# A change to a kernel

A Trainium2 kernel in Tile for eight cores. Each change is traced through the code before it is run; then its result is given, and at the end why.

## The inputs

From the reference program:

~~~python
kernel_name = 'mk_sandwich_d1_jaxref_r8_e9c993'
~~~

The reference program's inputs, by name, type and shape, before any split over the cores:

~~~text
L0_attn_x: bfloat16 [16, 512, 128]
L0_attn_wq_lat: bfloat16 [128, 32]
L0_attn_wk_lat: bfloat16 [128, 32]
L0_attn_wv_lat: bfloat16 [128, 32]
L0_attn_wq_heads: bfloat16 [32, 128]
L0_attn_wk_heads: bfloat16 [32, 128]
L0_attn_wv_heads: bfloat16 [32, 128]
L0_attn_w_proj: bfloat16 [128, 128]
L0_attn_b_proj: bfloat16 [128]
L0_ffn_Ws1: bfloat16 [128, 512]
L0_ffn_bs1: bfloat16 [512]
L0_ffn_Ws2: bfloat16 [256, 128]
L0_ffn_bs2: bfloat16 [128]
L0_ffn_We1: bfloat16 [12, 128, 768]
L0_ffn_be1: bfloat16 [12, 768]
L0_ffn_We2: bfloat16 [12, 384, 128]
L0_ffn_be2: bfloat16 [12, 128]
L0_ffn_Wr: bfloat16 [128, 12]
L0_ffn_br: bfloat16 [12]
~~~

## The kernel

This version passes the check below.

~~~python
import concourse.bass as bass
import concourse.tile as tile
from concourse import mybir
BF = mybir.dt.bfloat16
F16 = mybir.dt.float16
F32 = mybir.dt.float32
U32 = mybir.dt.uint32
ACTF = mybir.ActivationFunctionType
ALU = mybir.AluOpType
def input_shard_spec():
    return {"L0_attn_x": (("core_a", "core_b", "hbm"), None, None)}
def kernel(tc, ins, outs):
    nc = tc.nc
    out = outs[0]
    V, G, S, T = nc.vector, nc.gpsimd, nc.scalar, nc.tensor
    SC = 1.0 / (8.0 ** 0.5)
    EPS = 1e-5
    with tc.sbuf_pool(name="const", bufs=1) as cp, tc.sbuf_pool(name="work", bufs=2) as wp, \
            tc.sbuf_pool(name="pp", bufs=5) as ppool, \
            tc.psum_pool(name="ps_s", bufs=2) as ps_s, tc.psum_pool(name="ps_y", bufs=1) as ps_y, \
            tc.psum_pool(name="ps_m", bufs=2) as ps_m:
        x = cp.tile([128, 8, 128], BF, name="x")
        for b in range(2):
            nc.sync.dma_start(out=x[:, 4 * b:4 * b + 4, :], in_=ins["L0_attn_x"][b, :, :].rearrange("(t p) c -> p t c", p=128))
        lat = cp.tile([128, 96], BF, name="lat")
        hd = cp.tile([96, 384], BF, name="hd")
        G.memset(hd[:], 0.0)
        for i, n in enumerate("qkv"):
            nc.sync.dma_start(out=lat[:, 32 * i:32 * i + 32], in_=ins[f"L0_attn_w{n}_lat"][:, :])
            nc.sync.dma_start(out=hd[32 * i:32 * i + 32, 128 * i:128 * i + 128], in_=ins[f"L0_attn_w{n}_heads"][:, :])
        wproj = cp.tile([128, 128], BF, name="wproj")
        nc.sync.dma_start(out=wproj[:], in_=ins["L0_attn_w_proj"][:, :])
        rows = cp.tile([1, 128 + 128 + 12 + 1536], BF, name="rows")
        nc.sync.dma_start(out=rows[:, 0:128], in_=ins["L0_attn_b_proj"][:].rearrange("(o c) -> o c", o=1))
        nc.sync.dma_start(out=rows[:, 128:256], in_=ins["L0_ffn_bs2"][:].rearrange("(o c) -> o c", o=1))
        nc.sync.dma_start(out=rows[:, 256:268], in_=ins["L0_ffn_br"][:].rearrange("(o c) -> o c", o=1))
        nc.sync.dma_start(out=rows[:, 268:268 + 1536], in_=ins["L0_ffn_be2"][:, :].rearrange("(o e) c -> o (e c)", o=1))
        wr = cp.tile([128, 12], BF, name="wr")
        nc.sync.dma_start(out=wr[:], in_=ins["L0_ffn_Wr"][:, :])
        b1 = cp.tile([76, 128], BF, name="b1")
        nc.sync.dma_start(out=b1[0:72, :], in_=ins["L0_ffn_be1"][:, :].rearrange("e (c p) -> (e c) p", p=128))
        nc.sync.dma_start(out=b1[72:76, :], in_=ins["L0_ffn_bs1"][:].rearrange("(c p) -> c p", p=128))
        ws1 = cp.tile([128, 512], BF, name="ws1")
        nc.sync.dma_start(out=ws1[:], in_=ins["L0_ffn_Ws1"][:, :])
        ws2 = cp.tile([128, 2, 128], BF, name="ws2")
        nc.sync.dma_start(out=ws2[:], in_=ins["L0_ffn_Ws2"][:, :].rearrange("(k p) d -> p k d", p=128))
        we1 = cp.tile([128, 12, 768], BF, name="we1")
        we2 = cp.tile([128, 12, 3, 128], BF, name="we2")
        for e in range(0, 12, 3):
            nc.sync.dma_start(out=we1[:, e:e + 3, :], in_=ins["L0_ffn_We1"][e:e + 3, :, :].rearrange("e p h -> p e h"))
            nc.sync.dma_start(out=we2[:, e:e + 3, :, :], in_=ins["L0_ffn_We2"][e:e + 3, :, :].rearrange("e (k p) d -> p e k d", p=128))
        identb = cp.tile([128, 128], BF, name="identb")
        ident = cp.tile([128, 128], F16, name="ident")
        ones = cp.tile([128, 128], BF, name="ones")
        V.memset(ones[:], 1.0)
        G.affine_select(out=identb[:], in_=ones[:], pattern=[[1, 128]], compare_op=ALU.is_equal, fill=0.0, base=0, channel_multiplier=-1)
        V.tensor_copy(out=ident[:], in_=identb[:])
        onesj = cp.tile([128, 4, 32], BF, name="onesj")
        V.memset(onesj[:], 0.0)
        for j in range(4):
            V.memset(onesj[:, j, 8 * j:8 * j + 8], 1.0)
        mq = cp.tile([128, 4], F32, name="mq")
        V.tensor_reduce(out=mq[:], in_=identb[:].rearrange("p (i j d) -> p j i d", i=4, j=4), axis=mybir.AxisListType.XY, op=ALU.add)
        nhalf = cp.tile([128, 8], F32, name="nhalf")
        G.memset(nhalf[:], -0.5)
        iota12 = cp.tile([128, 12], F32, name="iota12")
        G.iota(iota12[:], pattern=[[1, 12]], base=0, channel_multiplier=0, allow_small_or_imprecise_dtypes=True)
        vp = []
        for b in range(2):
            t_ = cp.tile([128, 4, 16, 32], BF, name=f"vp{b}")
            G.memset(t_[:], 0.0)
            vp.append(t_)
        pt = ps_m.tile([96, 128], BF, name="pm", tag="m")
        T.transpose(pt[:], lat[:], identb[:])
        latT = cp.tile([96, 128], BF, name="latT")
        V.tensor_copy(out=latT[:], in_=pt[:])
        pw = ps_m.tile([128, 384], F32, name="pm", tag="m")
        T.matmul(pw[:], lhsT=latT[:], rhs=hd[:], start=True, stop=True)
        wqkv = cp.tile([128, 384], F16, name="wqkv")
        V.tensor_copy(out=wqkv[:], in_=pw[:])
        pb = ps_m.tile([128, 76], BF, name="pm", tag="m")
        T.transpose(pb[:], b1[:], identb[0:76, 0:76])
        bT = cp.tile([128, 76], F32, name="bT")
        V.tensor_copy(out=bT[:], in_=pb[:])
        def ln_stats(src, n, tag):
            st = wp.tile([128, n, 6], F32, name="st", tag="st" + tag)
            mv = wp.tile([128, n, 2], F32, name="mv", tag="mv" + tag)
            rs = wp.tile([128, n], F32, name="rs", tag="rs" + tag)
            for t in range(n):
                V.bn_stats(out=st[:, t, :], in_=src(t))
                V.bn_aggr(out=mv[:, t, :], in_=st[:, t, :])
            V.tensor_scalar(out=rs[:], in0=mv[:, :, 1], scalar1=EPS, scalar2=None, op0=ALU.add)
            G.tensor_tensor(out=rs[:], in0=rs[:], in1=nhalf[:, 0:n], op=ALU.pow)
            return mv, rs
        def normT(src, mv, rs, tag):
            xn = wp.tile([128, 4, 128], F16, name="xn", tag="xn" + tag)
            for t in range(4):
                V.tensor_scalar(out=xn[:, t, :], in0=src(t), scalar1=mv[:, t, 0:1], scalar2=rs[:, t:t + 1], op0=ALU.subtract, op1=ALU.mult)
            pT = ps_m.tile([128, 512], F16, name="pm", tag="m")
            for t in range(4):
                T.transpose(pT[:, 128 * t:128 * t + 128], xn[:, t, :], ident[:])
            xT = wp.tile([128, 512], F16, name="xT", tag="xT" + tag)
            V.tensor_copy(out=xT[:], in_=pT[:])
            return xn, xT
        mine = cp.tile([128, 8, 128], BF, name="mine")
        x1 = cp.tile([128, 8, 128], F32, name="x1")
        for b in range(2):
            mv, rs = ln_stats(lambda t: x[:, 4 * b + t, :], 4, "a")
            xn, xT = normT(lambda t: x[:, 4 * b + t, :], mv, rs, "a")
            pq = ps_m.tile([128, 512], F32, name="pm", tag="m")
            T.matmul(pq[:], lhsT=wqkv[:, 0:128], rhs=xT[:], start=True, stop=True)
            qT = wp.tile([128, 512], F16, name="qT")
            V.tensor_copy(out=qT[:], in_=pq[:])
            qm = wp.tile([128, 4, 512], F16, name="qm")
            for j in range(4):
                V.tensor_scalar(out=qm[:, j, :], in0=qT[:], scalar1=mq[:, j:j + 1], scalar2=None, op0=ALU.mult)
            pk = ps_m.tile([128, 512], F32, name="pm", tag="m")
            T.matmul(pk[:], lhsT=wqkv[:, 128:256], rhs=xT[:], start=True, stop=True)
            kT = wp.tile([128, 512], F16, name="kT")
            V.tensor_copy(out=kT[:], in_=pk[:])
            pv = ps_m.tile([128, 4, 128], F32, name="pm", tag="m")
            for t in range(4):
                T.matmul(pv[:, t, :], lhsT=xT[:, 128 * t:128 * t + 128], rhs=wqkv[:, 256:384], start=True, stop=True)
            pv5 = pv[:].rearrange("p t (i j d) -> p t i j d", i=4, j=4)
            for j in range(4):
                V.tensor_copy(out=vp[b][:, :, j::4, 8 * j:8 * j + 8], in_=pv5[:, :, :, j, :])
            Y = ps_y.tile([128, 512], F32, name="Y")
            D = ps_y.tile([128, 512], F32, name="D")
            groups = []
            for j in range(4):
                groups.append([(j, 0, 0, 0, 512)])
                groups.append([(j, 1, 0, 128, 384), (j, 3, 384, 384, 128)])
                if j % 2 == 1:
                    groups.append([(j - 1, 2, 0, 256, 256), (j, 2, 256, 256, 256)])
            for gi, segs in enumerate(groups):
                for sp in range(2):
                    s_ps = ps_s.tile([128, 2, 512], F32, name="s_ps")
                    for (j, kb, co, q0, n) in segs:
                        for s in range(2):
                            i = 2 * sp + s
                            T.matmul(s_ps[:, s, co:co + n], lhsT=kT[32 * i:32 * i + 32, 128 * kb:128 * kb + 128],
                                     rhs=qm[32 * i:32 * i + 32, j, q0:q0 + n], start=True, stop=True, tile_position=(32 * i, 0))
                    P = ppool.tile([128, 2, 512], BF, name="P")
                    S.activation(out=P[:], in_=s_ps[:], func=ACTF.Exp, scale=SC)
                    k = gi % 5
                    if len(segs) == 1:
                        v_ = P[:, :, 0:128]
                        pat = [[0, 2], [1, 128]]
                    elif segs[1][1] == 3:
                        v_ = P[:].rearrange("p s (a q) -> p s a q", a=4)[:, :, 0::3, :]
                        pat = [[0, 2], [0, 2], [1, 128]]
                    else:
                        v_ = P[:].rearrange("p s (a q) -> p s a q", a=2)[:, :, :, 0:128]
                        pat = [[0, 2], [0, 2], [1, 128]]
                    G.affine_select(out=v_, in_=v_, pattern=pat, compare_op=ALU.is_ge, fill=0.0, base=0, channel_multiplier=-1)
                    for dst, den in ((Y, 0), (D, 1)):
                        for (j, kb, co, q0, n) in segs:
                            for s in range(2):
                                i = 2 * sp + s
                                lh = onesj[:, j, :] if den else vp[b][:, kb, 4 * i + j, :]
                                T.matmul(dst[32 * i:32 * i + 32, q0:q0 + n], lhsT=lh, rhs=P[:, s, co:co + n],
                                         start=(gi == 0), stop=(gi == len(groups) - 1), tile_position=(0, 32 * i), skip_group_check=True)
            rec = wp.tile([128, 512], F32, name="rec")
            V.reciprocal(out=rec[:], in_=D[:])
            yT = wp.tile([128, 512], BF, name="yT")
            V.tensor_tensor(out=yT[:], in0=Y[:], in1=rec[:], op=ALU.mult)
            pa = ps_m.tile([128, 4, 128], F32, name="pm", tag="m")
            for t in range(4):
                T.matmul(pa[:, t, :], lhsT=yT[:, 128 * t:128 * t + 128], rhs=wproj[:], start=True, stop=False)
                T.matmul(pa[:, t, :], lhsT=ones[0:1, :], rhs=rows[:, 0:128], start=False, stop=True)
            mv, rs = ln_stats(lambda t: pa[:, t, :], 4, "b")
            x1b = x1[:, 4 * b:4 * b + 4, :]
            for t in range(4):
                V.tensor_scalar(out=x1b[:, t, :], in0=pa[:, t, :], scalar1=mv[:, t, 0:1], scalar2=rs[:, t:t + 1], op0=ALU.subtract, op1=ALU.mult)
            V.tensor_tensor(out=x1b, in0=x1b, in1=x[:, 4 * b:4 * b + 4, :], op=ALU.add)
            mv, rs = ln_stats(lambda t: x1b[:, t, :], 4, "c")
            xn2, xT2 = normT(lambda t: x1b[:, t, :], mv, rs, "c")
            pl = ps_m.tile([128, 4, 12], F32, name="pm", tag="m")
            for t in range(4):
                T.matmul(pl[:, t, :], lhsT=xT2[:, 128 * t:128 * t + 128], rhs=wr[:], start=True, stop=False)
                T.matmul(pl[:, t, :], lhsT=ones[0:1, :], rhs=rows[:, 256:268], start=False, stop=True)
            lg = wp.tile([128, 4, 12], F32, name="lg")
            V.tensor_copy(out=lg[:], in_=pl[:])
            mx = wp.tile([128, 4, 8], F32, name="mx")
            ix = wp.tile([128, 4, 8], U32, name="ix")
            ixf = wp.tile([128, 4, 2], F32, name="ixf")
            for t in range(4):
                V.max(out=mx[:, t, :], in_=lg[:, t, :])
                V.max_index(out=ix[:, t, :], in_max=mx[:, t, :], in_values=lg[:, t, :])
            V.tensor_copy(out=ixf[:], in_=ix[:, :, 0:2])
            dlt = wp.tile([128, 4], F32, name="dlt")
            V.tensor_tensor(out=dlt[:], in0=mx[:, :, 1], in1=mx[:, :, 0], op=ALU.subtract)
            w2 = wp.tile([128, 4, 2], F32, name="w2")
            S.activation(out=w2[:, :, 1], in_=dlt[:], func=ACTF.Exp, scale=1.0 / 1.5)
            V.tensor_scalar(out=w2[:, :, 0], in0=w2[:, :, 1], scalar1=1.0, scalar2=None, op0=ALU.add)
            V.reciprocal(out=w2[:, :, 0], in_=w2[:, :, 0])
            V.tensor_tensor(out=w2[:, :, 1], in0=w2[:, :, 1], in1=w2[:, :, 0], op=ALU.mult)
            gate = wp.tile([128, 4, 12], F32, name="gate")
            g2 = wp.tile([128, 4, 12], F32, name="g2")
            for t in range(4):
                V.tensor_scalar(out=gate[:, t, :], in0=iota12[:], scalar1=ixf[:, t, 0:1], scalar2=w2[:, t, 0:1], op0=ALU.is_equal, op1=ALU.mult)
                V.tensor_scalar(out=g2[:, t, :], in0=iota12[:], scalar1=ixf[:, t, 1:2], scalar2=w2[:, t, 1:2], op0=ALU.is_equal, op1=ALU.mult)
            V.tensor_tensor(out=gate[:], in0=gate[:], in1=g2[:], op=ALU.add)
            acc = wp.tile([128, 4, 128], F32, name="acc")
            for e in range(-1, 12):
                nk = 2 if e < 0 else 3
                act = wp.tile([128, 3, 512], BF, name="act")
                for c in range(nk):
                    if e < 0:
                        wa, wg = ws1[:, 128 * c:128 * c + 128], ws1[:, 256 + 128 * c:384 + 128 * c]
                        ba, bg = bT[:, 72 + c:73 + c], bT[:, 74 + c:75 + c]
                    else:
                        wa, wg = we1[:, e, 128 * c:128 * c + 128], we1[:, e, 384 + 128 * c:512 + 128 * c]
                        ba, bg = bT[:, 6 * e + c:6 * e + c + 1], bT[:, 6 * e + 3 + c:6 * e + 4 + c]
                    ph = ps_s.tile([128, 2, 512], F32, name="s_ps")
                    T.matmul(ph[:, 1, :], lhsT=wg, rhs=xT2[:], start=True, stop=True)
                    T.matmul(ph[:, 0, :], lhsT=wa, rhs=xT2[:], start=True, stop=True)
                    gel = wp.tile([128, 512], BF, name="gel")
                    S.activation(out=gel[:], in_=ph[:, 1, :], func=ACTF.Gelu, bias=bg)
                    V.scalar_tensor_tensor(out=act[:, c, :], in0=ph[:, 0, :], scalar=ba, in1=gel[:], op0=ALU.add, op1=ALU.mult)
                py = ps_m.tile([128, 4, 128], F32, name="pm", tag="m")
                for t in range(4):
                    for c in range(nk):
                        T.matmul(py[:, t, :], lhsT=act[:, c, 128 * t:128 * t + 128], rhs=(ws2[:, c, :] if e < 0 else we2[:, e, c, :]), start=(c == 0), stop=False)
                    T.matmul(py[:, t, :], lhsT=ones[0:1, :], rhs=(rows[:, 128:256] if e < 0 else rows[:, 268 + 128 * e:396 + 128 * e]), start=False, stop=True)
                if e < 0:
                    V.tensor_copy(out=acc[:], in_=py[:])
                else:
                    for t in range(4):
                        V.scalar_tensor_tensor(out=acc[:, t, :], in0=py[:, t, :], scalar=gate[:, t, e:e + 1], in1=acc[:, t, :], op0=ALU.mult, op1=ALU.add)
            mv, rs = ln_stats(lambda t: acc[:, t, :], 4, "d")
            for t in range(4):
                V.tensor_scalar(out=acc[:, t, :], in0=acc[:, t, :], scalar1=mv[:, t, 0:1], scalar2=rs[:, t:t + 1], op0=ALU.subtract, op1=ALU.mult)
            V.tensor_tensor(out=mine[:, 4 * b:4 * b + 4, :], in0=acc[:], in1=x1b, op=ALU.add)
        every = cp.tile([128, 8, 1024], BF, name="every")
        mf = mine[:].rearrange("p a c -> p (a c)")
        with tc.collective(replica_groups=[list(range(8))], shared_outs=[every[:]], sems=1) as cc:
            (recv,) = cc.sems
            cc.remote_dma_broadcast_einops(every[:], mf, remote_sem=recv, repeat="R p f -> S p R f")
            cc.wait_inc(recv, 16, acquire=[every[:]])
        ofl = out[:, :, :].rearrange("b (t p) c -> p (b t) c", p=128)
        for h in range(4):
            (nc.sync if h % 2 == 0 else nc.scalar).dma_start(
                out=ofl[:, 16 * h:16 * h + 16, :],
                in_=every[:, 2 * h:2 * h + 2, :].rearrange("p r (t c) -> p (r t) c", c=128))
~~~

## The check

Each version is built for the chip and then run in the instruction-level simulator with its race detector on. The run must end, and the outputs must be finite and agree with the reference within bounds. A version can fail by a data race, a semaphore race, a deadlock, NaN or inf, wrong values, a read of memory that it has not written, or a refusal by the build. The simulator fills memory that was never written with NaN and refuses most reads of bytes that still belong to an earlier tile. Tile gives a tile its slot at its first write; tiles of one tag take their slots in the order in which the code first writes them, while other ready work may be reordered; a deadlock over slots is found when the kernel is built.

## Change 1, to the kernel above

~~~diff
--- before.py
+++ after.py
@@ -5,8 +5,14 @@
 F16 = mybir.dt.float16
 F32 = mybir.dt.float32
 U32 = mybir.dt.uint32
+I16 = mybir.dt.int16
 ACTF = mybir.ActivationFunctionType
 ALU = mybir.AluOpType
+AX = mybir.AxisListType
+NS = 1024
+WIN = [min(512, NS // (r + 1)) for r in range(12)]
+ES = 768 + 384
+ET = mybir.EngineType
 def input_shard_spec():
     return {"L0_attn_x": (("core_a", "core_b", "hbm"), None, None)}
 def kernel(tc, ins, outs):
@@ -26,50 +32,73 @@
         hd = cp.tile([96, 384], BF, name="hd")
         G.memset(hd[:], 0.0)
         for i, n in enumerate("qkv"):
-            nc.sync.dma_start(out=lat[:, 32 * i:32 * i + 32], in_=ins[f"L0_attn_w{n}_lat"][:, :])
-            nc.sync.dma_start(out=hd[32 * i:32 * i + 32, 128 * i:128 * i + 128], in_=ins[f"L0_attn_w{n}_heads"][:, :])
+            nc.scalar.dma_start(out=lat[:, 32 * i:32 * i + 32], in_=ins[f"L0_attn_w{n}_lat"][:, :])
+            nc.scalar.dma_start(out=hd[32 * i:32 * i + 32, 128 * i:128 * i + 128], in_=ins[f"L0_attn_w{n}_heads"][:, :])
         wproj = cp.tile([128, 128], BF, name="wproj")
         nc.sync.dma_start(out=wproj[:], in_=ins["L0_attn_w_proj"][:, :])
-        rows = cp.tile([1, 128 + 128 + 12 + 1536], BF, name="rows")
-        nc.sync.dma_start(out=rows[:, 0:128], in_=ins["L0_attn_b_proj"][:].rearrange("(o c) -> o c", o=1))
-        nc.sync.dma_start(out=rows[:, 128:256], in_=ins["L0_ffn_bs2"][:].rearrange("(o c) -> o c", o=1))
-        nc.sync.dma_start(out=rows[:, 256:268], in_=ins["L0_ffn_br"][:].rearrange("(o c) -> o c", o=1))
-        nc.sync.dma_start(out=rows[:, 268:268 + 1536], in_=ins["L0_ffn_be2"][:, :].rearrange("(o e) c -> o (e c)", o=1))
-        wr = cp.tile([128, 12], BF, name="wr")
-        nc.sync.dma_start(out=wr[:], in_=ins["L0_ffn_Wr"][:, :])
-        b1 = cp.tile([76, 128], BF, name="b1")
-        nc.sync.dma_start(out=b1[0:72, :], in_=ins["L0_ffn_be1"][:, :].rearrange("e (c p) -> (e c) p", p=128))
-        nc.sync.dma_start(out=b1[72:76, :], in_=ins["L0_ffn_bs1"][:].rearrange("(c p) -> c p", p=128))
-        ws1 = cp.tile([128, 512], BF, name="ws1")
-        nc.sync.dma_start(out=ws1[:], in_=ins["L0_ffn_Ws1"][:, :])
+        bproj = cp.tile([1, 128], BF, name="bproj")
+        nc.sync.dma_start(out=bproj[:], in_=ins["L0_attn_b_proj"][:].rearrange("(o c) -> o c", o=1))
+        NB = 12 * 768
+        wraw = cp.tile([128, NB + 524], BF, name="wraw")
+        brow = cp.tile([128, 524], BF, name="brow")
+        G.memset(brow[96:128, :], 0.0)
+        brs = [cp.tile([128, 2304], BF, name=f"brs{i}") for i in range(2)]
+        for t_ in brs:
+            G.memset(t_[96:128, :], 0.0)
+        be = ins["L0_ffn_be1"][:, :].rearrange("(o e) h -> o (e h)", o=1)
+        one = lambda a: a.rearrange("(o c) -> o c", o=1)
+        nc.sync.dma_start(out=wraw[0:127, NB:NB + 512], in_=ins["L0_ffn_Ws1"][0:127, :])
+        nc.sync.dma_start(out=wraw[0:127, NB + 512:NB + 524], in_=ins["L0_ffn_Wr"][0:127, :])
+        nc.sync.dma_start(out=wraw[127:128, NB:NB + 512], in_=one(ins["L0_ffn_bs1"][:]))
+        nc.sync.dma_start(out=wraw[127:128, NB + 512:NB + 524], in_=one(ins["L0_ffn_br"][:]))
+        nc.sync.dma_start(out=brow[0:127, 0:512], in_=ins["L0_ffn_Ws1"][127:128, :].broadcast_to([127, 512]))
+        nc.sync.dma_start(out=brow[0:127, 512:524], in_=ins["L0_ffn_Wr"][127:128, :].broadcast_to([127, 12]))
+        nc.sync.dma_start(out=wraw[127:128, 0:NB], in_=be)
         ws2 = cp.tile([128, 2, 128], BF, name="ws2")
         nc.sync.dma_start(out=ws2[:], in_=ins["L0_ffn_Ws2"][:, :].rearrange("(k p) d -> p k d", p=128))
-        we1 = cp.tile([128, 12, 768], BF, name="we1")
-        we2 = cp.tile([128, 12, 3, 128], BF, name="we2")
+        b2 = cp.tile([13, 128], BF, name="b2")
+        nc.sync.dma_start(out=b2[0:12, :], in_=ins["L0_ffn_be2"][:, :])
+        nc.sync.dma_start(out=b2[12:13, :], in_=one(ins["L0_ffn_bs2"][:]))
+        wall = cp.tile([128, 12, ES], BF, name="wall")
+        wflat = wall[:].rearrange("p e h -> p (e h)")
         for e in range(0, 12, 3):
-            nc.sync.dma_start(out=we1[:, e:e + 3, :], in_=ins["L0_ffn_We1"][e:e + 3, :, :].rearrange("e p h -> p e h"))
-            nc.sync.dma_start(out=we2[:, e:e + 3, :, :], in_=ins["L0_ffn_We2"][e:e + 3, :, :].rearrange("e (k p) d -> p e k d", p=128))
+            nc.sync.dma_start(out=wraw[0:127, 768 * e:768 * (e + 3)].rearrange("p (e h) -> p e h", e=3),
+                              in_=ins["L0_ffn_We1"][e:e + 3, 0:127, :].rearrange("e p h -> p e h"))
+        for k in range(3):
+            nc.sync.dma_start(out=wall[:, :, 768 + 128 * k:896 + 128 * k], in_=ins["L0_ffn_We2"][:, 128 * k:128 * k + 128, :].rearrange("e p d -> p e d"))
         identb = cp.tile([128, 128], BF, name="identb")
         ident = cp.tile([128, 128], F16, name="ident")
         ones = cp.tile([128, 128], BF, name="ones")
+        tri = cp.tile([128, 128], BF, name="tri")
         V.memset(ones[:], 1.0)
         G.affine_select(out=identb[:], in_=ones[:], pattern=[[1, 128]], compare_op=ALU.is_equal, fill=0.0, base=0, channel_multiplier=-1)
+        G.affine_select(out=tri[:], in_=ones[:], pattern=[[1, 128]], compare_op=ALU.is_gt, fill=0.0, base=0, channel_multiplier=-1)
         V.tensor_copy(out=ident[:], in_=identb[:])
         onesj = cp.tile([128, 4, 32], BF, name="onesj")
         V.memset(onesj[:], 0.0)
         for j in range(4):
             V.memset(onesj[:, j, 8 * j:8 * j + 8], 1.0)
         mq = cp.tile([128, 4], F32, name="mq")
-        V.tensor_reduce(out=mq[:], in_=identb[:].rearrange("p (i j d) -> p j i d", i=4, j=4), axis=mybir.AxisListType.XY, op=ALU.add)
+        V.tensor_reduce(out=mq[:], in_=identb[:].rearrange("p (i j d) -> p j i d", i=4, j=4), axis=AX.XY, op=ALU.add)
         nhalf = cp.tile([128, 8], F32, name="nhalf")
         G.memset(nhalf[:], -0.5)
         iota12 = cp.tile([128, 12], F32, name="iota12")
         G.iota(iota12[:], pattern=[[1, 12]], base=0, channel_multiplier=0, allow_small_or_imprecise_dtypes=True)
+        iota_s = cp.tile([128, NS], F16, name="iota_s")
+        G.iota(iota_s[:], pattern=[[1, NS]], base=0, channel_multiplier=0, allow_small_or_imprecise_dtypes=True)
+        info0 = cp.tile([128, 4], F32, name="info0")
+        G.iota(info0[:], pattern=[[128, 4]], base=0, channel_multiplier=1, allow_small_or_imprecise_dtypes=True)
+        eoff = cp.tile([128, 12], F32, name="eoff")
+        G.iota(eoff[:], pattern=[[ES, 12]], base=0, channel_multiplier=0, allow_small_or_imprecise_dtypes=True)
         vp = []
+        xg = []
         for b in range(2):
             t_ = cp.tile([128, 4, 16, 32], BF, name=f"vp{b}")
             G.memset(t_[:], 0.0)
             vp.append(t_)
+            t_ = cp.tile([128, NS + 512], F16, name=f"xg{b}")
+            G.memset(t_[:, NS:], 0.0)
+            xg.append(t_)
         pt = ps_m.tile([96, 128], BF, name="pm", tag="m")
         T.transpose(pt[:], lat[:], identb[:])
         latT = cp.tile([96, 128], BF, name="latT")
@@ -78,10 +107,16 @@
         T.matmul(pw[:], lhsT=latT[:], rhs=hd[:], start=True, stop=True)
         wqkv = cp.tile([128, 384], F16, name="wqkv")
         V.tensor_copy(out=wqkv[:], in_=pw[:])
-        pb = ps_m.tile([128, 76], BF, name="pm", tag="m")
-        T.transpose(pb[:], b1[:], identb[0:76, 0:76])
-        bT = cp.tile([128, 76], F32, name="bT")
-        V.tensor_copy(out=bT[:], in_=pb[:])
+        ws1 = cp.tile([128, 524], F16, name="ws1")
+        wall16 = wflat.bitcast(F16).rearrange("p (e h) -> p e h", e=12)
+        def fold_weights():
+            V.tensor_tensor(out=ws1[:], in0=wraw[:, NB:], in1=brow[:], op=ALU.subtract)
+            for e in range(0, 12, 3):
+                cs = slice(768 * e, 768 * (e + 3))
+                r3 = lambda a: a.rearrange("p (e h) -> p e h", e=3)
+                br_ = brs[(e // 3) % 2]
+                nc.sync.dma_start(out=r3(br_[0:127, :]), in_=ins["L0_ffn_We1"][e:e + 3, 127:128, :].rearrange("e p h -> p e h").broadcast_to([127, 3, 768]))
+                V.tensor_tensor(out=wall16[:, e:e + 3, 0:768], in0=r3(wraw[:, cs]), in1=r3(br_[:]), op=ALU.subtract)
         def ln_stats(src, n, tag):
             st = wp.tile([128, n, 6], F32, name="st", tag="st" + tag)
             mv = wp.tile([128, n, 2], F32, name="mv", tag="mv" + tag)
@@ -92,10 +127,12 @@
             V.tensor_scalar(out=rs[:], in0=mv[:, :, 1], scalar1=EPS, scalar2=None, op0=ALU.add)
             G.tensor_tensor(out=rs[:], in0=rs[:], in1=nhalf[:, 0:n], op=ALU.pow)
             return mv, rs
-        def normT(src, mv, rs, tag):
+        def normT(src, mv, rs, tag, one_col=False):
             xn = wp.tile([128, 4, 128], F16, name="xn", tag="xn" + tag)
             for t in range(4):
                 V.tensor_scalar(out=xn[:, t, :], in0=src(t), scalar1=mv[:, t, 0:1], scalar2=rs[:, t:t + 1], op0=ALU.subtract, op1=ALU.mult)
+            if one_col:
+                V.memset(xn[:, :, 127:128], 1.0)
             pT = ps_m.tile([128, 512], F16, name="pm", tag="m")
             for t in range(4):
                 T.transpose(pT[:, 128 * t:128 * t + 128], xn[:, t, :], ident[:])
@@ -104,7 +141,7 @@
             return xn, xT
         mine = cp.tile([128, 8, 128], BF, name="mine")
         x1 = cp.tile([128, 8, 128], F32, name="x1")
-        for b in range(2):
+        def attn(b):
             mv, rs = ln_stats(lambda t: x[:, 4 * b + t, :], 4, "a")
             xn, xT = normT(lambda t: x[:, 4 * b + t, :], mv, rs, "a")
             pq = ps_m.tile([128, 512], F32, name="pm", tag="m")
@@ -142,7 +179,6 @@
                                      rhs=qm[32 * i:32 * i + 32, j, q0:q0 + n], start=True, stop=True, tile_position=(32 * i, 0))
                     P = ppool.tile([128, 2, 512], BF, name="P")
                     S.activation(out=P[:], in_=s_ps[:], func=ACTF.Exp, scale=SC)
-                    k = gi % 5
                     if len(segs) == 1:
                         v_ = P[:, :, 0:128]
                         pat = [[0, 2], [1, 128]]
@@ -167,71 +203,175 @@
             pa = ps_m.tile([128, 4, 128], F32, name="pm", tag="m")
             for t in range(4):
                 T.matmul(pa[:, t, :], lhsT=yT[:, 128 * t:128 * t + 128], rhs=wproj[:], start=True, stop=False)
-                T.matmul(pa[:, t, :], lhsT=ones[0:1, :], rhs=rows[:, 0:128], start=False, stop=True)
+                T.matmul(pa[:, t, :], lhsT=ones[0:1, :], rhs=bproj[:], start=False, stop=True)
             mv, rs = ln_stats(lambda t: pa[:, t, :], 4, "b")
             x1b = x1[:, 4 * b:4 * b + 4, :]
             for t in range(4):
                 V.tensor_scalar(out=x1b[:, t, :], in0=pa[:, t, :], scalar1=mv[:, t, 0:1], scalar2=rs[:, t:t + 1], op0=ALU.subtract, op1=ALU.mult)
             V.tensor_tensor(out=x1b, in0=x1b, in1=x[:, 4 * b:4 * b + 4, :], op=ALU.add)
             mv, rs = ln_stats(lambda t: x1b[:, t, :], 4, "c")
-            xn2, xT2 = normT(lambda t: x1b[:, t, :], mv, rs, "c")
+            return normT(lambda t: x1b[:, t, :], mv, rs, "c", one_col=True)
+        def route(b, xT2):
             pl = ps_m.tile([128, 4, 12], F32, name="pm", tag="m")
             for t in range(4):
-                T.matmul(pl[:, t, :], lhsT=xT2[:, 128 * t:128 * t + 128], rhs=wr[:], start=True, stop=False)
-                T.matmul(pl[:, t, :], lhsT=ones[0:1, :], rhs=rows[:, 256:268], start=False, stop=True)
+                T.matmul(pl[:, t, :], lhsT=xT2[:, 128 * t:128 * t + 128], rhs=ws1[:, 512:524], start=True, stop=True)
             lg = wp.tile([128, 4, 12], F32, name="lg")
             V.tensor_copy(out=lg[:], in_=pl[:])
             mx = wp.tile([128, 4, 8], F32, name="mx")
             ix = wp.tile([128, 4, 8], U32, name="ix")
-            ixf = wp.tile([128, 4, 2], F32, name="ixf")
+            ixf = wp.tile([128, 2, 4], F32, name="ixf")
             for t in range(4):
                 V.max(out=mx[:, t, :], in_=lg[:, t, :])
                 V.max_index(out=ix[:, t, :], in_max=mx[:, t, :], in_values=lg[:, t, :])
-            V.tensor_copy(out=ixf[:], in_=ix[:, :, 0:2])
+            V.tensor_copy(out=ixf[:], in_=ix[:, :, 0:2].rearrange("p t k -> p k t"))
+            sel2 = wp.tile([128, 2, 4, 12], F32, name="sel2")
+            for k in range(2):
+                V.tensor_tensor(out=sel2[:, k, :, :], in0=iota12[:].unsqueeze(1).broadcast_to([128, 4, 12]),
+                                in1=ixf[:, k, :].unsqueeze(2).broadcast_to([128, 4, 12]), op=ALU.is_equal)
+            sel = wp.tile([128, 4, 12], BF, name="sel")
+            V.tensor_tensor(out=sel[:], in0=sel2[:, 0], in1=sel2[:, 1], op=ALU.add)
+            pc = ps_m.tile([128, 5, 12], F32, name="pm", tag="m")
+            for t in range(4):
+                T.matmul(pc[:, t + 1:5, :], lhsT=ones[:], rhs=sel[:, t, :].unsqueeze(1).broadcast_to([128, 4 - t, 12]), start=(t == 0), stop=False, skip_group_check=True)
+            T.matmul(pc[:, 0:4, :], lhsT=tri[:], rhs=sel[:], start=False, stop=True, skip_group_check=True)
             dlt = wp.tile([128, 4], F32, name="dlt")
             V.tensor_tensor(out=dlt[:], in0=mx[:, :, 1], in1=mx[:, :, 0], op=ALU.subtract)
-            w2 = wp.tile([128, 4, 2], F32, name="w2")
-            S.activation(out=w2[:, :, 1], in_=dlt[:], func=ACTF.Exp, scale=1.0 / 1.5)
-            V.tensor_scalar(out=w2[:, :, 0], in0=w2[:, :, 1], scalar1=1.0, scalar2=None, op0=ALU.add)
-            V.reciprocal(out=w2[:, :, 0], in_=w2[:, :, 0])
-            V.tensor_tensor(out=w2[:, :, 1], in0=w2[:, :, 1], in1=w2[:, :, 0], op=ALU.mult)
-            gate = wp.tile([128, 4, 12], F32, name="gate")
-            g2 = wp.tile([128, 4, 12], F32, name="g2")
-            for t in range(4):
-                V.tensor_scalar(out=gate[:, t, :], in0=iota12[:], scalar1=ixf[:, t, 0:1], scalar2=w2[:, t, 0:1], op0=ALU.is_equal, op1=ALU.mult)
-                V.tensor_scalar(out=g2[:, t, :], in0=iota12[:], scalar1=ixf[:, t, 1:2], scalar2=w2[:, t, 1:2], op0=ALU.is_equal, op1=ALU.mult)
-            V.tensor_tensor(out=gate[:], in0=gate[:], in1=g2[:], op=ALU.add)
-            acc = wp.tile([128, 4, 128], F32, name="acc")
-            for e in range(-1, 12):
-                nk = 2 if e < 0 else 3
+            w2 = wp.tile([128, 2, 4], F32, name="w2")
+            S.activation(out=w2[:, 1, :], in_=dlt[:], func=ACTF.Exp, scale=1.0 / 1.5)
+            V.tensor_scalar(out=w2[:, 0, :], in0=w2[:, 1, :], scalar1=1.0, scalar2=None, op0=ALU.add)
+            V.reciprocal(out=w2[:, 0, :], in_=w2[:, 0, :])
+            V.tensor_tensor(out=w2[:, 1, :], in0=w2[:, 1, :], in1=w2[:, 0, :], op=ALU.mult)
+            gt2 = wp.tile([128, 2, 4, 12], F32, name="gt2")
+            G.tensor_tensor(out=gt2[:], in0=sel2[:], in1=w2[:].unsqueeze(3).broadcast_to([128, 2, 4, 12]), op=ALU.mult)
+            gate = wp.tile([128, 4, 13], BF, name="gate")
+            G.memset(gate[:, :, 12:13], 1.0)
+            G.tensor_tensor(out=gate[:, :, 0:12], in0=gt2[:, 0], in1=gt2[:, 1], op=ALU.add)
+            info = wp.tile([128, 4, 2, 2], F16, name="info")
+            for k in range(2):
+                G.tensor_copy(out=info[:, :, k, 0], in_=info0[:])
+                G.tensor_copy(out=info[:, :, k, 1], in_=w2[:, k, :])
+            cnt = wp.tile([128, 5, 12], F32, name="cnt")
+            V.tensor_copy(out=cnt[:], in_=pc[:])
+            key = wp.tile([128, 12], F32, name="key")
+            V.scalar_tensor_tensor(out=key[:], in0=cnt[:, 4, :], scalar=16.0, in1=iota12[:], op0=ALU.mult, op1=ALU.subtract)
+            q12 = [128, 12, 12]
+            cm = wp.tile([128, 2, 12, 12], F32, name="cm")
+            V.tensor_tensor(out=cm[:, 0], in0=key[:].unsqueeze(1).broadcast_to(q12), in1=key[:].unsqueeze(2).broadcast_to(q12), op=ALU.is_gt)
+            V.tensor_tensor(out=cm[:, 1], in0=cm[:, 0], in1=cnt[:, 4, :].unsqueeze(1).broadcast_to(q12), op=ALU.mult)
+            ro = wp.tile([128, 2, 12], F32, name="ro")
+            V.tensor_reduce(out=ro[:], in_=cm[:], axis=AX.X, op=ALU.add)
+            posE = wp.tile([128, 4, 12], F32, name="posE")
+            V.tensor_tensor(out=posE[:], in0=cnt[:, 0:4, :], in1=ro[:, 1, :].unsqueeze(1).broadcast_to([128, 4, 12]), op=ALU.add)
+            pp_ = wp.tile([128, 2, 4, 12], F32, name="pp_")
+            V.tensor_tensor(out=pp_[:], in0=sel2[:], in1=posE[:].unsqueeze(1).broadcast_to([128, 2, 4, 12]), op=ALU.mult)
+            pos = wp.tile([128, 2, 4], F32, name="pos")
+            V.tensor_reduce(out=pos[:], in_=pp_[:], axis=AX.X, op=ALU.add)
+            vals = wp.tile([128, 2, 12], F32, name="vals")
+            V.tensor_copy(out=vals[:, 0], in_=eoff[:])
+            V.tensor_copy(out=vals[:, 1], in_=ro[:, 1])
+            R = wp.tile([128, 12, 12], F32, name="R")
+            V.tensor_tensor(out=R[:], in0=iota12[:].unsqueeze(2).broadcast_to(q12), in1=ro[:, 0, :].unsqueeze(1).broadcast_to(q12), op=ALU.is_equal)
+            Rv = wp.tile([128, 2, 12, 12], F32, name="Rv")
+            for k in range(2):
+                V.tensor_tensor(out=Rv[:, k], in0=R[:], in1=vals[:, k, :].unsqueeze(1).broadcast_to(q12), op=ALU.mult)
+            regs = wp.tile([128, 2, 12], F32, name="regs")
+            V.tensor_reduce(out=regs[:], in_=Rv[:], axis=AX.X, op=ALU.add)
+            ri = wp.tile([128, 2, 16], I16, name="ri")
+            V.tensor_copy(out=ri[:, :, 0:12], in_=regs[:])
+            return pos, info, gate, ri
+        def onehots(b, pos):
+            P = wp.tile([128, 4, 2, NS], F16, name="Poh", bufs=1)
+            for t in range(4):
+                for k in range(2):
+                    V.tensor_scalar(out=P[:, t, k, :], in0=iota_s[:], scalar1=pos[:, k, t:t + 1], scalar2=None, op0=ALU.is_equal)
+            return P
+        def dispatch(b, P, xn2, info):
+            for h in range(2):
+                px = ps_m.tile([128, 512], F32, name="pm", tag="m")
+                for t in range(4):
+                    for k in range(2):
+                        T.matmul(px[:], lhsT=xn2[:, t, :], rhs=P[:, t, k, 512 * h:512 * h + 512], start=(t + k == 0), stop=(t == 3 and k == 1))
+                V.tensor_copy(out=xg[b][:, 512 * h:512 * h + 512], in_=px[:])
+            pi = ps_m.tile([128, 8, 2], F32, name="pm", tag="m")
+            for blk in range(8):
+                for t in range(4):
+                    for k in range(2):
+                        T.matmul(pi[:, blk, :], lhsT=P[:, t, k, 128 * blk:128 * blk + 128], rhs=info[:, t, k, :], start=(t + k == 0), stop=(t == 3 and k == 1))
+            sinfo = wp.tile([128, 8, 2], F32, name="sinfo")
+            V.tensor_copy(out=sinfo[:], in_=pi[:])
+            Pw = wp.tile([128, 8, 512], BF, name="Pw", bufs=1)
+            for blk in range(8):
+                G.tensor_scalar(out=Pw[:, blk, :], in0=iota_s[:, 0:512], scalar1=sinfo[:, blk, 0:1], scalar2=sinfo[:, blk, 1:2], op0=ALU.is_equal, op1=ALU.mult)
+            return Pw
+        def geglu(dst, nch, W, wa, wg, rhs):
+            per = max(1, min(nch, 512 // W))
+            for c0 in range(0, nch, per):
+                n = min(per, nch - c0)
+                ph = ps_s.tile([128, 2, 512], F32, name="s_ps")
+                for g in (1, 0):
+                    for c in range(n):
+                        T.matmul(ph[:, g, W * c:W * c + W], lhsT=(wg if g else wa)(c0 + c), rhs=rhs, start=True, stop=True)
+                gel = wp.tile([128, 512], BF, name="gel")
+                S.activation(out=gel[:, 0:n * W], in_=ph[:, 1, 0:n * W], func=ACTF.Gelu)
+                V.tensor_tensor(out=dst[:, c0:c0 + n, 0:W], in0=ph[:, 0, 0:n * W].rearrange("p (c w) -> p c w", c=n),
+                                in1=gel[:, 0:n * W].rearrange("p (c w) -> p c w", c=n), op=ALU.mult)
+        def shared(b, xT2):
+            acts = wp.tile([128, 2, 512], BF, name="acts")
+            geglu(acts, 2, 512, lambda c: ws1[:, 128 * c:128 * c + 128], lambda c: ws1[:, 256 + 128 * c:384 + 128 * c], xT2[:])
+            return acts
+        def experts(b, ri):
+            yg = wp.tile([128, NS + 512], BF, name="yg")
+            why = "argsort of 12 expert counts; starts are sums of counts"
+            _, wo = nc.values_load_multi_w_load_instructions(ri[0:1, 0, 0:12], engines=[ET.PE], min_val=0, max_val=11 * ES, skip_runtime_bounds_check_because=why)
+            _, so = nc.values_load_multi_w_load_instructions(ri[0:1, 1, 0:12], engines=[ET.PE], min_val=0, max_val=NS, skip_runtime_bounds_check_because=why)
+            _, sv = nc.values_load_multi_w_load_instructions(ri[0:1, 1, 0:12], engines=[ET.DVE], min_val=0, max_val=NS, skip_runtime_bounds_check_because=why)
+            w16 = wflat.bitcast(F16)
+            for r in range(12):
+                W = WIN[r]
                 act = wp.tile([128, 3, 512], BF, name="act")
-                for c in range(nk):
-                    if e < 0:
-                        wa, wg = ws1[:, 128 * c:128 * c + 128], ws1[:, 256 + 128 * c:384 + 128 * c]
-                        ba, bg = bT[:, 72 + c:73 + c], bT[:, 74 + c:75 + c]
-                    else:
-                        wa, wg = we1[:, e, 128 * c:128 * c + 128], we1[:, e, 384 + 128 * c:512 + 128 * c]
-                        ba, bg = bT[:, 6 * e + c:6 * e + c + 1], bT[:, 6 * e + 3 + c:6 * e + 4 + c]
-                    ph = ps_s.tile([128, 2, 512], F32, name="s_ps")
-                    T.matmul(ph[:, 1, :], lhsT=wg, rhs=xT2[:], start=True, stop=True)
-                    T.matmul(ph[:, 0, :], lhsT=wa, rhs=xT2[:], start=True, stop=True)
-                    gel = wp.tile([128, 512], BF, name="gel")
-                    S.activation(out=gel[:], in_=ph[:, 1, :], func=ACTF.Gelu, bias=bg)
-                    V.scalar_tensor_tensor(out=act[:, c, :], in0=ph[:, 0, :], scalar=ba, in1=gel[:], op0=ALU.add, op1=ALU.mult)
-                py = ps_m.tile([128, 4, 128], F32, name="pm", tag="m")
-                for t in range(4):
-                    for c in range(nk):
-                        T.matmul(py[:, t, :], lhsT=act[:, c, 128 * t:128 * t + 128], rhs=(ws2[:, c, :] if e < 0 else we2[:, e, c, :]), start=(c == 0), stop=False)
-                    T.matmul(py[:, t, :], lhsT=ones[0:1, :], rhs=(rows[:, 128:256] if e < 0 else rows[:, 268 + 128 * e:396 + 128 * e]), start=False, stop=True)
-                if e < 0:
-                    V.tensor_copy(out=acc[:], in_=py[:])
-                else:
-                    for t in range(4):
-                        V.scalar_tensor_tensor(out=acc[:, t, :], in0=py[:, t, :], scalar=gate[:, t, e:e + 1], in1=acc[:, t, :], op0=ALU.mult, op1=ALU.add)
-            mv, rs = ln_stats(lambda t: acc[:, t, :], 4, "d")
-            for t in range(4):
-                V.tensor_scalar(out=acc[:, t, :], in0=acc[:, t, :], scalar1=mv[:, t, 0:1], scalar2=rs[:, t:t + 1], op0=ALU.subtract, op1=ALU.mult)
-            V.tensor_tensor(out=mine[:, 4 * b:4 * b + 4, :], in0=acc[:], in1=x1b, op=ALU.add)
+                geglu(act, 3, W, lambda c: w16[:, bass.ds(wo[r] + 128 * c, 128)], lambda c: w16[:, bass.ds(wo[r] + 384 + 128 * c, 128)],
+                      xg[b][:, bass.ds(so[r], W)])
+                py = ps_m.tile([128, 512], F32, name="pm", tag="m")
+                for c in range(3):
+                    T.matmul(py[:, 0:W], lhsT=wflat[:, bass.ds(wo[r] + 768 + 128 * c, 128)], rhs=act[:, c, 0:W], start=(c == 0), stop=(c == 2))
+                V.tensor_copy(out=yg[:, bass.ds(sv[r], W)], in_=py[:, 0:W])
+            return yg
+        def combine(b, yg, Pw, gate, acts):
+            pt_ = ps_m.tile([128, 8, 128], BF, name="pm", tag="m")
+            for blk in range(8):
+                T.transpose(pt_[:, blk, :], yg[:, 128 * blk:128 * blk + 128], identb[:])
+            ys = wp.tile([128, 8, 128], BF, name="ys")
+            V.tensor_copy(out=ys[:], in_=pt_[:])
+            pg = ps_m.tile([13, 512], BF, name="pm", tag="m")
+            for t in range(4):
+                T.transpose(pg[:, 128 * t:128 * t + 128], gate[:, t, :], identb[:])
+            gT = wp.tile([13, 512], BF, name="gT")
+            V.tensor_copy(out=gT[:], in_=pg[:])
+            po = ps_m.tile([128, 4, 128], F32, name="pm", tag="m")
+            for t in range(4):
+                ts = slice(128 * t, 128 * t + 128)
+                T.matmul(po[:, t, :], lhsT=gT[:, ts], rhs=b2[:], start=True, stop=False)
+                for c in range(2):
+                    T.matmul(po[:, t, :], lhsT=acts[:, c, ts], rhs=ws2[:, c, :], start=False, stop=False)
+                for blk in range(8):
+                    T.matmul(po[:, t, :], lhsT=Pw[:, blk, ts], rhs=ys[:, blk, :], start=False, stop=(blk == 7))
+            mv, rs = ln_stats(lambda t: po[:, t, :], 4, "d")
+            fin = wp.tile([128, 4, 128], F32, name="fin")
+            for t in range(4):
+                V.tensor_scalar(out=fin[:, t, :], in0=po[:, t, :], scalar1=mv[:, t, 0:1], scalar2=rs[:, t:t + 1], op0=ALU.subtract, op1=ALU.mult)
+            V.tensor_tensor(out=mine[:, 4 * b:4 * b + 4, :], in0=fin[:], in1=x1[:, 4 * b:4 * b + 4, :], op=ALU.add)
+        def ffn(b, xn2, xT2):
+            pos, info, gate, ri = route(b, xT2)
+            acts = shared(b, xT2)
+            P = onehots(b, pos)
+            Pw = dispatch(b, P, xn2, info)
+            yg = experts(b, ri)
+            combine(b, yg, Pw, gate, acts)
+        a0 = attn(0)
+        fold_weights()
+        ffn(0, *a0)
+        a1 = attn(1)
+        ffn(1, *a1)
         every = cp.tile([128, 8, 1024], BF, name="every")
         mf = mine[:].rearrange("p a c -> p (a c)")
         with tc.collective(replica_groups=[list(range(8))], shared_outs=[every[:]], sems=1) as cc:
~~~

### Trace

1. Hunks in order.
 - Header: `I16`, `NS = 1024`, `WIN`, `ES = 1152`, `ET`.
 - Loads: `lat`/`hd` move to the scalar queue. `rows`, `wr`, `b1`, `we1` and `we2` go. `bproj`, `wraw`, `brow`, two `brs`, `b2` and `wall` come.
 - Constants: `tri`, `iota_s`, `info0`, `eoff`, `xg`.
 - `bT` goes; `fold_weights` writes `ws1` and the fp16 part of `wall`.
 - `normT` gains `one_col`; the loop over `b` becomes `attn`.
 - New `route`, `onehots`, `dispatch`, `geglu`, `shared`, `experts`, `combine`. PSUM tags stay `s_ps`, `Y`, `D` and `m`; `experts` loads registers on PE and DVE.

2. Space. The const pool holds `wall` 27648, `wraw` 19480, `every` 16384, `brs` 9216, `vp` 8192 and `xg` 6144 bytes, with the rest about 104100 together. The work pool holds `Poh` 16384 and `Pw` 8192 once; doubled are `qm` 8192, `yg` 6144, `act` 6144, six of 4096 (`xn`, `xT`, `rec`, `acts`, `ys`, `fin`), four of 2048 (`qT`, `yT`, `gel`, `gT`) and small tiles of roughly 10 KB. That is about 87500, and `pp` adds 10240. The sum, near 202000, is under the roughly 208 KiB (212992) that the Trainium skill's SBUF page leaves usable, with about 11 KB spare. PSUM: `s_ps` 2×2 banks, `Y` and `D` one each, `m` two, so eight. `pt_` is 8·128·2 = 2048 bytes, exactly one bank.

3. Bias folding. Does dropping feature 127 keep the product? After the norm a row sums to zero, so xn[127] is minus the sum of the others, and W[p] − W[127] for p < 127 carries the same product. Column 127 of `xn` is set to 1.0, and row 127 of `wraw` holds the biases. Row 127 of the subtrahend must be zero: `G.memset(brow[96:128, :], 0.0)` and the same for `brs`, and the DMAs cover only 0:127, so row 127 stays 0. The memset and the DMA overlap on 96..126, and Tile orders them on tile accesses.

4. `fold_weights` trips. e=0 fills brs[0], e=3 brs[1], e=6 brs[0] again after the first subtraction has read it, e=9 brs[1]. All of `wraw[:, 0:9216]` is written: rows 0..126 by four loads, row 127 by `be`. `wall16[:, e:e+3, 0:768]` is a same-width view of the tile, and We2 fills columns 768..1151 as bf16. `ws1` is written before `route` reads it in code order.

5. Prefix counts in `pc`. `T.matmul(pc[:, t + 1:5, :], ... start=(t == 0)` writes columns 1..4 first and clears the bank's bits. t=1 adds on 2..4, t=2 on 3..4, t=3 on 4. Then `pc[:, 0:4, :]` comes without start. Is column 0 unwritten? Its bits were cleared by the first matmul, so by the PSUM page's rule it is overwritten, while 1..3 accumulate. `tri` keeps column − partition > 0, so token i counts p < i. Column 4 holds totals. All are small integers, exact.

6. Ranking. `key = 16*cnt - iota` is distinct for every expert. `cm[:,0][a,b]` is key[b] > key[a]; its sum over b is the rank of a, and the second half sums the counts of bigger experts, the start of a. `R[r,e]` is one where rank e equals r, so `regs[0,r]` is the weight offset and `regs[1,r]` the start. The largest is 11·1152 = 12672, inside int16. `ri[:, :, 12:16]` is never read.

7. Slots. 512 tokens times two choices fill exactly 1024 positions, each once. `iota_s` in fp16 is exact to 1023, so `is_equal` against fp32 `pos` is sound. `xg` columns 0..1023 come from `px`, 1024..1535 from the memset. `info` carries ids to 511, exact in fp16, and weights with fp16 rounding.

8. Windows. Is a window ever shorter than its expert's count? The r-th largest count is at most 1024/(r+1), and no expert exceeds 512 since a token's two choices differ: WIN = 512, 512, 341, 256, ..., 85. For r=0, start 0, columns 0..511 are written; a surplus past the count is overwritten by r=1 at its start. The last r=11 may reach past 1024 into `yg`'s extra 512. A start of 1024 with at most 512 stays in bounds. So columns 0..1023 of `yg` hold final values, provided the DVE copies land in order; they are one engine's writes to one tile, ordered by Tile's tracking.

9. `geglu`. r=0: per=1, three trips. r=2: W=341, 512//341=1. r=3: W=256, per=2, trips of 2 and 1. r=5: 170·3=510 fits one bank. Each piece is complete when its matmul ends, so a later start's clearing of bits takes no data. The DVE multiply has one PSUM input, and fp16 meets fp16, bf16 meets bf16. The weight slice ends at most at 12672+1152 = 13824, the row's end.

10. `combine`. bf16 transposes fill bf16 PSUM tiles with unit step. In `po`, each t opens with the bias matmul and closes at blk=7 before the next t starts. `gate[:, :, 12]` is 1.0 and `b2[12]` is `bs2`. `Pw` rows are slots and `ys` rows are slots, so the contraction agrees. GpSimd's operands (`info0`, `w2`, `sel2`, `gt2`, `sinfo`, `iota_s` among them) are all SBUF.

11. Deadlock. `m` has two slots. In `route`, `pl` is copied out before `pc` needs more; `px`, `px`, `pi` each have a copy; `pt_`, `pg` and `po` are consumed without a later `m` tile being needed first. `Poh` and `Pw` with one slot wait in b=1 for b=0's readers, which precede them. No cycle appears.

12. Operand rules. Can the 4-D elementwise patterns be expressed? `gt2` and `pp_` collapse to two free dims, since `sel2` is contiguous and each broadcast is at one end. The reduces write fp32. The register loads take int16 operands, and many live registers stay on PE; the Trainium skill does not say whether the builder accepts that, and the helper's body is not printed. This stays the open doubt.

13. Numbers. Router weights are now rounded to fp16 after a subtraction, a relative error near 2^-11, so only near ties in the top two could flip. The gate for the expert bias is bf16, a small term. Both look within bounds.

14. Weighing. No certain fault is found. The riskiest access is the register-addressed window into `yg` and `xg`; it is closed by `WIN = [min(512, NS // (r + 1)) ...]` with the 512-column tails. The remaining doubt is a build refusal over register loads, or a near-tie flip. The forecast is a pass.

Verdict before the run: it passes the check (chance of passing: 77 in 100).

### Result

The version passed the check.

## Why change 1 passed

A near version was refused by the build:

~~~text
ValueError: Not enough space for pool "pp" with 10 kb per partition, max_allocated=0 in MemoryType.SB. There was 6.53125 kb per partition left
Pool allocated at kernel.py:31
~~~

From that version to this one (the hunks that bear on the fault; 2 others are left out):

~~~diff
--- before.py
+++ after.py
@@ -41,6 +41,9 @@
         NB = 12 * 768
         wraw = cp.tile([128, NB + 524], BF, name="wraw")
-        brow = cp.tile([128, NB + 524], BF, name="brow")
+        brow = cp.tile([128, 524], BF, name="brow")
         G.memset(brow[96:128, :], 0.0)
+        brs = [cp.tile([128, 2304], BF, name=f"brs{i}") for i in range(2)]
+        for t_ in brs:
+            G.memset(t_[96:128, :], 0.0)
         be = ins["L0_ffn_be1"][:, :].rearrange("(o e) h -> o (e h)", o=1)
         one = lambda a: a.rearrange("(o c) -> o c", o=1)
@@ -111,9 +111,11 @@
         wall16 = wflat.bitcast(F16).rearrange("p (e h) -> p e h", e=12)
         def fold_weights():
-            V.tensor_tensor(out=ws1[:], in0=wraw[:, NB:], in1=brow[:, NB:], op=ALU.subtract)
+            V.tensor_tensor(out=ws1[:], in0=wraw[:, NB:], in1=brow[:], op=ALU.subtract)
             for e in range(0, 12, 3):
                 cs = slice(768 * e, 768 * (e + 3))
                 r3 = lambda a: a.rearrange("p (e h) -> p e h", e=3)
-                V.tensor_tensor(out=wall16[:, e:e + 3, 0:768], in0=r3(wraw[:, cs]), in1=r3(brow[:, cs]), op=ALU.subtract)
+                br_ = brs[(e // 3) % 2]
+                nc.sync.dma_start(out=r3(br_[0:127, :]), in_=ins["L0_ffn_We1"][e:e + 3, 127:128, :].rearrange("e p h -> p e h").broadcast_to([127, 3, 768]))
+                V.tensor_tensor(out=wall16[:, e:e + 3, 0:768], in0=r3(wraw[:, cs]), in1=r3(br_[:]), op=ALU.subtract)
         def ln_stats(src, n, tag):
             st = wp.tile([128, n, 6], F32, name="st", tag="st" + tag)
~~~

The tightest place is SBUF space. In the near version `brow` was `[128, NB + 524]` BF: 9740 × 2 = 19480 bytes per partition. The message says pool "pp" needs 10 kb and 6.53125 kb (6688 bytes) was left, so the shortfall was 3552 bytes.

In this version `brow` is `[128, 524]`, 1048 bytes, and the two `brs` buffers of `[128, 2304]` take 2 × 4608 = 9216. Together that is 10264, a saving of 9216 bytes. Hence 6688 + 9216 = 15904 remain before "pp" and about 5664 after it. The deciding rule is in the message: the pool must fit in what is left.

The saving is safe because `br_ = brs[(e // 3) % 2]` refills a buffer that an earlier `V.tensor_tensor` has read, and Tile orders that access. Row 127 stays zero: `G.memset(t_[96:128, :], 0.0)` writes it and the loads fill only `br_[0:127, :]`. So the bias row of `wraw` passes through the subtraction unchanged.

The other new risk is the moving windows. Rank r holds at most 1024 // (r + 1) slots, no expert holds more than 512, and a surplus write is overwritten by later ranks or falls in the 512-column tail. A chip run: not run.

The trace in hindsight. The forecast was right. Step 2 reached the right conclusion on space, but with a wrong sum. "four of 2048 (`qT`, `yT`, `gel`, `gT`)" omits `kT`: there are five. "small tiles of roughly 10 KB" should be about 12.9 KB, and "about 87500" about 92.7 KB. "The sum, near 202000" should be about 207200, so "about 11 KB spare" should be about 5.8 KB, close to the 5664 bytes that follow from the message. Steps 3 to 6 and 8 close the value risks. Step 12 left the register loads open because the helper is not printed; the pass settles that the build accepts them. Step 13's near-tie doubt is settled for the test's inputs only.

To carry over. When a change adds resident buffers to a nearly full SBUF, list every work-pool tile, multiply by its `bufs`, and add up in bytes before trusting a margin. When a buffer is shrunk to a rotating pair, check that rows set once are never covered by the refills.
